# A change to a kernel

A Trainium2 kernel in raw Bass. Each change is traced through the code before it is run; then its result is given, and at the end why.

## The inputs

From the reference program:

~~~python
kernel_name = 'mk_seq_postln_d1_jaxref_r8_9aef4d'
~~~

The reference program's inputs, by name, type and shape:

~~~text
L0_attn_x: float32 [2, 2048, 128]
L0_attn_Wq: float32 [128, 512]
L0_attn_Wk: float32 [128, 512]
L0_attn_Wv: float32 [128, 128]
L0_attn_Wb: float32 [128, 4]
L0_attn_Wg: float32 [128, 128]
L0_attn_Wo: float32 [128, 128]
L0_attn_norm_w: float32 [32]
L0_ffn_gate_w: float32 [8, 128]
L0_ffn_w1: float32 [8, 128, 448]
L0_ffn_w2: float32 [8, 448, 128]
L0_ffn_w3: float32 [8, 128, 448]
~~~

## The kernel

This version passes the check below. Parts that the changes do not touch are left out, as marked.

~~~python
from contextlib import ExitStack
import numpy as np
import concourse.bass as bass
from concourse import mybir
F32 = mybir.dt.float32
F32R = mybir.dt.float32r
BF16 = mybir.dt.bfloat16
I32 = mybir.dt.int32
U32 = mybir.dt.uint32
ALU = mybir.AluOpType
ACT = mybir.ActivationFunctionType
AX = mybir.AxisListType
P = 128
B, S, D = 2, 2048, 128
H, DK, DV = 4, 128, 32
E, F, TOPK = 8, 448, 2
CAP = int(S * TOPK / E * 1.25)
FC, FT = F // P, F % P
HID = 2 * FC + 1
# ... lines 20 to 24 left out
CT = CAP // P
# ... lines 26 to 44 left out
def bank(kind, n, part=0):
# ... lines 46 to 49 left out
def wait(eng, sem, value):
    if isinstance(value, int) and value <= 0:
        return
    eng.wait_ge(sem, value)
def apart(eng):
    eng.nop(nofuse=True)
class Link:
    def __init__(self, eng, sem):
        self.eng, self.sem, self.n, self.off = eng, sem, 0, 0
    def mark(self, ins):
        ins.then_inc(self.sem, 1)
        self.n += 1
        return self.n + self.off
    def until(self, value):
        self.eng.wait_ge(self.sem, value)
    def __call__(self, ins):
        self.until(self.mark(ins))
    def enter(self, step, per_step):
        self.start, self.per, self.off = self.n, per_step, step * per_step
    def leave(self, steps):
        assert self.n - self.start == self.per, (self.n - self.start, self.per)
        self.n, self.off = self.start + self.per * steps, 0
def bc(ap, axis, n):
    shape = list(ap.shape)
    shape.insert(axis, n)
# ... lines 75 to 80 stand in the diff
def fill_of(s):
    i, g = s % 4 - 1, s // 4
    return HID * g + (1 + 2 * i if i >= 0 else 0)
def filled_by(fill):
    i, g = fill % HID, fill // HID
    return 4 * g + (i + 1) // 2, i % 2 == 1
def flipped(k):
    return (XB, slice(0, 512)) if k == 0 else (REST, slice(256, 256 + P))
def build(nc, x, xT, WkT, WqT, Wvb, Wg, Wo, norm_w, gateT, w13_in, w2, out):
    xs_d = nc.dram_tensor("slots_in", (ROWS + SPARE, W), F32, kind="Internal").ap()
    x1_d = nc.dram_tensor("x1_store", (NT * P + 2 * CAP, D), F32, kind="Internal").ap()
    ad_d = nc.dram_tensor("a_diag", (U * 4, 2 * BLK), F32, kind="Internal").ap()
    xi_d = nc.dram_tensor("inv16", (2, U * P, 16), F32, kind="Internal").ap()
    bd_d = nc.dram_tensor("den_store", (2, U, P), F32, kind="Internal").ap()
    def tile_of(rows, t):
        return rows.rearrange("(b t p) d -> p b t d", b=B, p=P)[:, :, t, :]
    ctx = ExitStack()
    with ctx:
        def sb(name, shape, dt=F32):
            return ctx.enter_context(nc.sbuf_tensor(name, shape, dt))
        def sem(name):
            return ctx.enter_context(nc.semaphore(name))
        ps = ctx.enter_context(nc.psum_tensor("ps", [P, 8, 512], F32))
        ident = sb("ident", [P, P])
# ... lines 105 to 123 left out
        spare_y = sb("spare_y", [P, 2, CT])
# ... lines 125 to 207 left out
        w2s = sb("w2s", [P, 2, FC + 1, D])
        xe = sb("xe", [P, 2, CT, W])
# ... lines 210 to 212 left out
        hb = sb("hb", [P, 2, FC + 1, CAP])
        filled_s = sb("filled_s", [P, CT])
        row_m = sb("row_m", [P, CT])
        row_k = sb("row_k", [P, CT])
        row_f = sb("row_f", [P, CT])
        row = sb("row", [P, 2, CT], U32)
        gs = sb("gs", [P, 2, CT])
        x1c = xk[:, 0, 8:12].rearrange("p (a j) d -> p a j d", a=2)
        yo = xk[:, 0, 12:16].rearrange("p (a j) d -> p a j d", a=2)
        ye = xk[:, 1, 0:2 * CT].rearrange("p (a i) d -> p a i d", a=2)
# ... lines 223 to 314 left out
        w2_ld = [sem("w2_ld0"), sem("w2_ld1")]
        wh_ready = sem("wh_ready")
        wl_ready = sem("wl_ready")
        xl_ready = sem("xl_ready")
        xe_ld = [sem("xe_ld0"), sem("xe_ld1")]
        xeT_mm = sem("xeT_mm")
        xeT_ready = sem("xeT_ready")
        h_mm = sem("h_mm")
        hs_ready = sem("hs_ready")
        h_ready = sem("h_ready")
        y_mm = sem("y_mm")
        ye_ready = sem("ye_ready")
        row_ready = sem("row_ready")
        y_back = [sem("y_back0"), sem("y_back1")]
        x1c_ld = [sem("x1c_ld0"), sem("x1c_ld1")]
        cve_ready = sem("cve_ready")
        crstd_ready = sem("crstd_ready")
        yo_ready = sem("yo_ready")
        out_st = [sem("out_st0"), sem("out_st1")]
        rows_ld = [sem(f"rows_ld{g}") for g in range(NP // LG)]
        var_ready = sem("var_ready")
        rstd_ready = sem("rstd_ready")
        scale_ready = sem("scale_ready")
        last_ready = sem("last_ready")
# ... lines 339 to 344 stand in the diff
        @block.sync
        def _(sp):
            part = S // XT_CHUNKS
            def load_xT(k):
                sp.dma_start(xTs[:, :, k * part:(k + 1) * part],
                             xT.rearrange("d (b s) -> d b s", b=B)[:, :, k * part:(k + 1) * part]).then_inc(xT_ld[k], 16)
            sp.dma_start(wkT[:], WkT.rearrange("(h k) d -> k h d", k=DK)).then_inc(wk_ld, 16)
            load_xT(0)
            sp.dma_start(wvb[:], Wvb[:, :]).then_inc(wv_ld, 16)
            sp.dma_start(wqT[:], WqT.rearrange("(h k) d -> k h d", k=DK)).then_inc(w_ld, 16)
            for dst, src in ((wg, Wg), (wo0, Wo), (gt, gateT)):
                sp.dma_start(dst[:], src[:, :]).then_inc(w_ld, 16)
            for h in range(H):
                sp.dma_start(nw[h * DV:(h + 1) * DV, :], norm_w.rearrange("(d o) -> d o", o=1)).then_inc(w_ld, 16)
            for k in range(1, XT_CHUNKS):
                load_xT(k)
            x_rows = x.rearrange("(b t p) d -> p b t d", b=B, p=P)
            for k in range(2):
                half = slice(k * NP // 2, (k + 1) * NP // 2)
                for b in range(B):
                    sp.dma_start(xk[:, b, half, :], x_rows[:, b, half, :]).then_inc(xk_ld[k], 16)
            blocks = ad_d.rearrange("b (k x) -> (b k) x", x=BLK)[:, 0:512].rearrange("b (r c) -> b r c", c=32)[:, :, 0:16]
            diagonal = ad_d.rearrange("b (r x) -> (b r) x", x=33)[:, 0:1].rearrange("(u p) o -> p u o", u=U)
            def send_inverse(n):
# ... lines 369 to 383 left out
                wait(sp, ab_ld, 16 * n)
                wait(sp, ss_ld, 16 * n)
                for k in range(4):
                    sp.dma_start(ad_d[k::4, 0:1024].rearrange("u (r c) -> r u c", c=32),
                                 A[32 * k:32 * k + 32, n % 3, :, 32 * k:32 * k + 32]).then_inc(a_st, 16)
            def load_blocks(n):
                wait(sp, c2_out, n)
                sp.wait_ge(den_st, 16 * n + 16)
                sp.dma_start(denb[:], bd_d[n % 2].rearrange("u (k r) -> (u k) r", r=16)).then_inc(den_ld, 16)
                sp.wait_ge(a_st, 64 * n + 64)
                sp.dma_start(ab[:].rearrange("p (r c) -> p r c", c=16), blocks).then_inc(ab_ld, 16)
                wait(sp, sq_out, n - 1)
                sp.dma_start(ssd[:, n % 2, :].unsqueeze(2), diagonal, allow_slow_non_contiguous=True).then_inc(ss_ld, 16)
            def store_x1(p):
                sp.wait_ge(x1_ready, p + 1)
                sp.dma_start(tile_of(x1_d[0:NT * P], p), x1[:, p % 2, :, 0, 0:D]).then_inc(x1_st[p % 2], 16)
            for p in range(NP + LAST):
                at(load_blocks, p - 1)
                at(send_inverse, p - 2)
                at(load_inverse, p - 2)
                at(store_x1, p - 5)
                at(send_blocks, p)
            xs_n = xs_d[0:ROWS, :].rearrange("(n p i) d -> n p i d", p=P, i=CT)
            def load_weights(n, e, par):
# ... lines 408 to 414 stand in the diff
                             ).then_inc(w2_ld[par], 16)
            def load_slots(n, par):
                wait(sp, xeT_mm, n - 1)
                wait(sp, row_ready, n - 1)
                sp.dma_start(xe[:, par], xs_n[bass.ds(n, 1)].rearrange("o p i d -> p (o i) d")).then_inc(xe_ld[par], 16)
            def load_unit(n, e, par):
                load_weights(n, e, par)
                load_slots(n, par)
            def load_c(c, par):
                wait(sp, yo_ready, c - 1)
                sp.dma_start(x1c[:, par], x1_d[0:NT * P].rearrange("(t p) d -> p t d", p=P)
                             [:, bass.ds(2 * c, 2), :]).then_inc(x1c_ld[par], 16)
            def store_c(c, par):
                sp.wait_ge(yo_ready, c + 1)
                sp.dma_start(out.rearrange("(t p) d -> p t d", p=P)[:, bass.ds(2 * c, 2), :],
                             yo[:, par]).then_inc(out_st[par], 16)
            load_weights(0, 0, 0)
            load_weights(1, 1, 1)
            sp.wait_ge(scat[0], 64 * (NP // 2))
            sp.wait_ge(scat[1], 64 * (NP // 2))
            sp.wait_ge(x1_st[0], 16 * (NP // 2))
            sp.wait_ge(x1_st[1], 16 * (NP // 2))
            load_slots(0, 0)
            load_slots(1, 1)
            with sp.Fori(0, E // 2 - 1) as i:
                for par in range(2):
# ... lines 441 to 468 stand in the diff
                             rows_l[:, tiles_of(g), :]).then_inc(last_st, 16)
            for par in range(2):
                sp.wait_ge(out_st[par], 16 * NC // 4)
            sp.wait_ge(last_st, 16 * NP // LG)
        @block.tensor
        def _(pe):
            mm = nc.tensor.matmul
            def free_bank(kind, n, part=0):
                i = PLACE[kind, n, part] - 3
                if i >= 0:
                    old, m, k = FILLS[i]
                    done, per = emptied[old]
                    pe.wait_ge(done, per * m + k + 1)
                return PLACE[kind, n, part] % 3
            def have_x(n):
                pe.wait_ge(xT_ld[n * XT_CHUNKS // NP], 16)
            def setup_keys():
                pe.wait_ge(wk_ld, 16)
                for h in range(H):
                    last = mm(ps[:, LV, D * h:D * h + D], wkT[:, h, :], wkT[:, h, :], start=True, stop=True)
                last.then_inc(setup_mm, 1)
            def setup_rest():
                pe.wait_ge(w_ld, 16 * (4 + H))
                for h in range(H):
                    last = mm(ps[:, ZA, D * h:D * h + D], wqT[:, h, :], wkT[:, h, :], start=True, stop=True)
                last.then_inc(setup_mm, 1)
                pe.wait_ge(consts_dve, 1)
                mm(ps[:, MB, 0:E], avg[:], gt[:], start=True, stop=True).then_inc(setup_mm, 1)
# ... lines 497 to 500 left out
                mm(ps[:, OB, 256:256 + E], woT[:], rx[:, D:XW], start=True, stop=True).then_inc(setup_mm, 1)
            def keys(n, g):
                have_x(n)
                to = free_bank("y", n, g)
                for k in range(2):
                    last = mm(ps[:, to, 256 * k:256 * k + 256].rearrange("p (b t) -> p b t", b=B),
                              Mk[:, 2 * g + k, :], xTs[:, :, cols(n)], start=True, stop=True)
                last.then_inc(fill_mm, 1)
            def values(n):
                to = free_bank("v", n)
                for b in range(B):
                    mm(ps[:, to, P * b:P * b + P], xTs[:, b, cols(n)], wvb[:, 0:H * DV], start=True, stop=True)
                mm(ps[0:H, to, 256:512].rearrange("p (b t) -> p b t", b=B), wvb[:, H * DV:VW], xTs[:, :, cols(n)],
                   start=True, stop=True).then_inc(fill_mm, 1)
            def key_key(n, b):
                pe.wait_ge(y_free, 2 * n + 2)
                to = free_bank("kk", n, b)
                mm(ps[:, to, :], xTs[:, b, cols(n)], y[:, n % 3, b].rearrange("p h t -> p (h t)"),
                   start=True, stop=True).then_inc(fill_mm, 1)
            def queries(n, g):
# ... lines 521 to 523 left out
                for k in range(2):
                    last = mm(ps[:, to, 256 * k:256 * k + 256].rearrange("p (b t) -> p b t", b=B),
                              Nq[:, 2 * g + k, :], xTs[:, :, cols(n)], start=True, stop=True)
                last.then_inc(fill_mm, 1)
            def key_query(n, b):
                pe.wait_ge(gq_out, 2 * n + 2)
                to = free_bank("kq", n, b)
                mm(ps[:, to, :], xTs[:, b, cols(n)], gq[:, n % 2, b].rearrange("p h t -> p (h t)"),
                   start=True, stop=True).then_inc(fill_mm, 1)
            def gate_in(n):
                to = free_bank("g", n)
                mm(ps[:, to, 0:2 * P].rearrange("p (b t) -> p b t", b=B), wg[:], xTs[:, :, cols(n)],
                   start=True, stop=True).then_inc(fill_mm, 1)
            def z_32(n):
                pe.wait_ge(xh_out, n + 1)
                wait(pe, t128_out, n)
                apart(pe)
                for u in range(U):
                    for k in range(4):
                        s = slice(32 * k, 32 * k + 32)
                        last = mm(ps[s, LV, 16 * u:16 * u + 16], A[s, n % 3, u, s], xh[s, n % 2, u, :],
                                  start=True, stop=True)
                last.then_inc(z32_mm, 1)
            def w_32(n):
                pe.wait_ge(z32_out, n + 1)
                apart(pe)
                for u in range(U):
                    for k in range(4):
                        s = slice(32 * k, 32 * k + 32)
                        last = mm(ps[s, LV, 256 + 16 * u:256 + 16 * u + 16], xi[s, n % 2, u, :], z32[s, u, :],
                                  start=True, stop=True)
                last.then_inc(w32_mm, 1)
            def z_64(n):
                pe.wait_ge(x32_out, n + 1)
                apart(pe)
                for u in range(U):
                    for m in range(2):
                        s, t = slice(64 * m, 64 * m + 32), slice(64 * m + 32, 64 * m + 64)
                        last = mm(ps[s, LV, 32 * u:32 * u + 32], A[t, n % 3, u, s], x32T[t, n % 2, u, :],
                                  start=True, stop=True)
                last.then_inc(z64_mm, 1)
            def w_64(n):
                pe.wait_ge(z64_out, n + 1)
                apart(pe)
                for u in range(U):
                    for m in range(2):
                        s = slice(64 * m, 64 * m + 32)
                        last = mm(ps[s, LV, 256 + 32 * u:256 + 32 * u + 32], x32[s, u, :], z64[s, u, :],
                                  start=True, stop=True)
                last.then_inc(w64_mm, 1)
            def z_128(n):
                pe.wait_ge(tdiag_out, n + 1)
                pe.wait_ge(t64_out, n + 1)
                apart(pe)
                for h in range(H):
                    for b in range(B):
                        u, s = H * b + h, slice(64 * b, 64 * b + 64)
                        last = mm(ps[s, LV, 64 * h:64 * h + 64], A[64:128, n % 3, u, 0:64], TT[64:128, u, 64:128],
                                  start=True, stop=True)
                last.then_inc(z128_mm, 1)
            def w_128(n):
# ... lines 585 to 587 left out
                apart(pe)
                for h in range(H):
                    for b in range(B):
                        s = slice(64 * b, 64 * b + 64)
                        last = mm(ps[s, LV, 256 + 64 * h:256 + 64 * h + 64], x64[s, h, :], z128[s, h, :],
                                  start=True, stop=True)
                last.then_inc(w128_mm, 1)
            def state_keys(p):
# ... lines 596 to 600 left out
                apart(pe)
                for b in range(B):
                    for h in range(H):
                        last = mm(ps[DV * h:DV * h + DV, CB, P * b:P * b + P], Zs[:, b, DV * h:DV * h + DV],
# ... lines 605 to 611 left out
            def deltas(p):
                pe.wait_ge(r_out, p + 1)
                pe.wait_ge(t128_out, p + 1)
                apart(pe)
                for u in range(U):
                    b, h = u // H, u % H
                    last = mm(ps[DV * h:DV * h + DV, CB, P * b:P * b + P], R[:, u, :], TT[:, u, :],
# ... lines 619 to 625 left out
            def state_queries(p):
                wait(pe, orms_out, p)
                apart(pe)
                for b in range(B):
                    for h in range(H):
                        mm(ps[DV * h:DV * h + DV, OB, P * b:P * b + P], Zs[:, b, DV * h:DV * h + DV],
                           gq[:, p % 2, b, h, :], start=(b == 0), stop=False, skip_group_check=True)
            def new_state(p):
# ... lines 634 to 639 left out
                for b in range(B):
                    last = mm(ps[:, ZA, P * b:P * b + P], xk[:, b, p, :],
# ... lines 642 to 644 left out
            def outputs(p):
                pe.wait_ge(d_out, p + 1)
                pe.wait_ge(pt_out, 2 * p + 2)
                apart(pe)
                for u in range(U):
                    b, h = u // H, u % H
                    last = mm(ps[DV * h:DV * h + DV, OB, P * b:P * b + P], dl[:, u, :], PT[:, p % 2, u, :],
                              start=False, stop=True, skip_group_check=True)
                last.then_inc(o_mm, 1)
            def head_sums(p):
                pe.wait_ge(o_out, p + 1)
                mm(ps[:, OB, 256:512], heads[:], osq[:], start=True, stop=True).then_inc(sum_mm, 1)
            def project_x(p):
# ... lines 658 to 661 left out
                for b in range(B):
                    mm(ps[:, MB, XW * b:XW * b + XW], xTs[:, b, cols(p)], rx[:], start=(b == 0), stop=False,
                       skip_group_check=True)
            def project(p):
                pe.wait_ge(og_out, p + 1)
                for b in range(B):
                    last = mm(ps[:, MB, XW * b:XW * b + XW], og[:, P * b:P * b + P], wox[:], start=False, stop=True,
                              skip_group_check=True)
                last.then_inc(proj_mm, 1)
            def count(p):
                if p:
                    mm(ps[:, ZA, 256:256 + B * E], rest[:], M[:, 1 - p % 2].rearrange("p b e -> p (b e)"),
# ... lines 674 to 676 left out
                mm(ps[:, ZA, 256:256 + B * E], tri[:], M[:, p % 2].rearrange("p b e -> p (b e)"),
# ... lines 678 to 688 left out
                at(w_128, p - 4)
                at(gate_in, p - 3)
                at(queries, p - 3, 0)
                at(deltas, p - 4)
                at(state_queries, p - 4)
                at(queries, p - 3, 1)
                at(turn_deltas, p - 4)
                at(key_key, p - 1, 1)
                if p == 1:
                    setup_rest()
                at(count, p - 5)
                at(z_32, p - 3)
                at(outputs, p - 4)
                at(project_x, p - 4)
                at(keys, p, 0)
                at(w_32, p - 3)
                at(new_state, p - 4)
                at(key_query, p - 3, 0)
                at(z_64, p - 3)
                at(head_sums, p - 4)
                at(state_keys, p - 3)
                at(keys, p, 1)
                at(w_64, p - 3)
# ... lines 712 to 718 stand in the diff
                                               xe[:, par, i, 0:D], ident[:])
                last.then_inc(xeT_mm, 1)
            def hidden(n, par):
                pe.wait_ge(wl_ready, 2 * n + 2)
                pe.wait_ge(xl_ready, 2 * n + 2)
                wh = w13h[:, par].rearrange("p k f -> p (k f)")
                wl = w13l[:, par].rearrange("p k f -> p (k f)")
                for s in range(8):
                    c1, c3, g = chunks_of(s)
                    cols = slice(HALF * g, HALF * g + HALF)
                    for k, c in enumerate((c1, c3)):
                        if c is None:
                            continue
                        fill = fill_of(s) + k
                        old, m = (fill - 5, n) if fill >= 5 else (10 + fill if fill < 4 else 9, n - 1)
                        group, first = filled_by(old)
                        if first:
                            wait(pe, hs_ready, 8 * m + group + 1)
                        else:
                            wait(pe, h_ready, 8 * m + group + 1)
                        for t, (w_, x_) in enumerate(((wh, xeTh), (wh, xeTl), (wl, xeTh))):
                            last = mm(ps[:, HB[fill % 5], 0:HALF], w_[:, P * c:P * c + P], x_[:, par, cols],
                                      start=(t == 0), stop=(t == 2))
                    last.then_inc(h_mm, 1)
# ... lines 743 to 758 stand in the diff
                flip(n + 1, 1 - par)
                down(n, par)
            flip(0, 0)
            for par in range(2):
                unit(par, par)
            with pe.Fori(1, B * E // 2 - 1) as i:
                for par in range(2):
                    unit(2 * i + par, par)
            hidden(B * E - 2, 0)
            flip(B * E - 1, 1)
            down(B * E - 2, 0)
            hidden(B * E - 1, 1)
            down(B * E - 1, 1, ahead=False)
        @block.scalar
        def _(act):
            link = Link(act, link_act)
            af = nc.scalar.activation
            nc.scalar.preload_act_table_set("natural_log_exp_and_others")
            def filled(kind, n, part=0):
                act.wait_ge(fill_mm, PLACE[kind, n, part] + 1)
                return PLACE[kind, n, part] % 3
            def keys_out(n, g):
                src = filled("y", n, g)
                wait(act, ks_mm, n - 2)
                af(y[:, n % 3, :, 2 * g:2 * g + 2, :].rearrange("p b h t -> p h b t"),
                   ps[:, src, :].rearrange("p (h b t) -> p h b t", h=2, b=B), ACT.Copy).then_inc(y_free, 1)
            def values_out(n):
                src = filled("v", n)
                wait(act, den_st, 16 * (n - 1))
                af(eb[:, n % 2], ps[0:H, src, 256:512], ACT.Exp, scale=-1.0).then_inc(den_out, 1)
                wait(act, vk_out, n - 1)
                af(V[:, n % 2], ps[:, src, 0:256].rearrange("p (b c) -> p b c", b=B), ACT.Copy).then_inc(v_out, 1)
            def key_key_out(n, b):
                src = filled("kk", n, b)
                wait(act, z128_mm, n - 2)
                af(A[:, n % 3, H * b:H * b + H, :], ps[:, src, :].rearrange("p (h t) -> p h t", h=H),
                   ACT.Copy).then_inc(a_out, 1)
            def queries_out(n, g):
                src = filled("gq", n, g)
                wait(act, o_mm, n - 1)
                af(gq[:, n % 2, :, 2 * g:2 * g + 2, :].rearrange("p b h t -> p h b t"),
                   ps[:, src, :].rearrange("p (h b t) -> p h b t", h=2, b=B), ACT.Copy).then_inc(gq_out, 1)
            def gate_out(n):
                src = filled("g", n)
                wait(act, silu_out, n)
                af(G[:], ps[:, src, 0:2 * P], ACT.Copy)
                af(eg[:], ps[:, src, 0:2 * P], ACT.Exp, scale=-1.0).then_inc(g_out, 1)
            def gate_sigmoid(n):
                act.wait_ge(g_out, n + 1)
                link(af(lsg[:], eg[:], ACT.Ln, bias=one[:]))
                af(sg[:], lsg[:], ACT.Exp, scale=-1.0).then_inc(sg_out, 1)
            def key_norms(n):
                act.wait_ge(ss_ld, 16 * n + 16)
                wait(act, vk_out, n - 1)
                link(af(lns[:], ssd[:, n % 2], ACT.Ln, bias=tiny[:]))
                af(sq[:, n % 2], lns[:], ACT.Exp, scale=0.5).then_inc(sq_out, 1)
            def deltas_out(p):
                act.wait_ge(dT_mm, p + 1)
                af(dT[:], ps[:, CB, 0:256].rearrange("p (b t) -> p b t", b=B), ACT.Copy).then_inc(dT_out, 1)
            def deltas_turned(p):
                act.wait_ge(tr2_mm, p + 1)
                wait(act, o_mm, p)
                af(dl[:].rearrange("p u d -> p (u d)"), ps[:, CB, 256:512], ACT.Copy).then_inc(d_out, 1)
            def t_diag(n):
                act.wait_ge(x32_out, n + 1)
                wait(act, dT_mm, n)
                for k in range(4):
                    s = slice(32 * k, 32 * k + 32)
                    last = af(TT[s, :, 32 * k:32 * k + 32], x32T[s, n % 2], ACT.Copy)
                last.then_inc(tdiag_out, 1)
            def x64_diag(n):
                wait(act, w128_mm, n)
                for b in range(B):
                    for k in range(2):
                        s = slice(32 * k, 32 * k + 32)
                        last = af(x64[64 * b + 32 * k:64 * b + 32 * k + 32, :, 32 * k:32 * k + 32],
                                  x32[s, H * b:H * b + H, :], ACT.Copy)
                last.then_inc(x64_act, 1)
            def z128_copy(n):
                act.wait_ge(z128_mm, n + 1)
                wait(act, w128_mm, n)
                af(z128[:], ps[:, LV, 0:256].rearrange("p (h c) -> p h c", h=H), ACT.Copy).then_inc(z128_out, 1)
            def t128_copy(n):
                act.wait_ge(w128_mm, n + 1)
                for b in range(B):
                    last = af(TT[0:64, H * b:H * b + H, 64:128],
                              ps[64 * b:64 * b + 64, LV, 256:512].rearrange("p (h c) -> p h c", h=H), ACT.Copy,
                              scale=-1.0)
                last.then_inc(t128_out, 1)
            def outputs_out(p):
                act.wait_ge(o_mm, p + 1)
                wait(act, og_out, p)
                af(osq[:], ps[:, OB, 0:2 * P], ACT.Square)
                af(o[:], ps[:, OB, 0:2 * P], ACT.Copy).then_inc(o_out, 1)
            def head_norms(p):
                act.wait_ge(sum_mm, p + 1)
                link(af(oln[:], ps[:, OB, 256:512], ACT.Ln, scale=1.0 / DV, bias=eps[:]))
                af(orms[:], oln[:], ACT.Exp, scale=-0.5).then_inc(orms_out, 1)
            def x1_rstd(p):
                act.wait_ge(ve_out, p + 1)
                link(af(vl[:], ve[:], ACT.Ln))
                af(rstd[:], vl[:], ACT.Exp, scale=-0.5).then_inc(rstd_out, 1)
            def softmax(p):
                act.wait_ge(nm_out, p + 1)
                for j in range(2):
                    last = af(e8[:, j, :], v8[:, j, :], ACT.Exp, scale=rstd[:, j:j + 1], bias=nm[:, j:j + 1],
# ... lines 865 to 867 left out
            af(Mk[:].rearrange("p h d -> p (h d)"), ps[:, LV, :], ACT.Copy).then_inc(setup_act, 1)
            for p in range(NP + LAST):
# ... lines 870 to 883 left out
                at(t_diag, p - 5)
                at(head_norms, p - 6)
                at(keys_out, p - 2, 0)
                at(keys_out, p - 2, 1)
                at(x64_diag, p - 5)
                at(values_out, p - 2)
                if p == 2:
                    act.wait_ge(consts_dve, 1)
                    act.wait_ge(setup_mm, 2)
                    af(Nq[:].rearrange("p h d -> p (h d)"), ps[:, ZA, :], ACT.Copy, scale=SCALE).then_inc(setup_act, 1)
                    act.wait_ge(consts_pool, 1)
                if 2 <= p < 4:
                    for k in range((p - 2) * XS_ZEROS // 2, (p - 1) * XS_ZEROS // 2):
                        act.dma_start(xs_d[k * 8 * P:(k + 1) * 8 * P, :].rearrange("(p r) d -> p (r d)", p=P),
                                      zeros[:]).then_inc(xs_zero, 16)
            def turn(n, par):
                act.wait_ge(xeT_mm, n + 1)
                wait(act, h_mm, 8 * (n - 1))
                for k, to in ((1, slice(512, CAP)), (0, slice(0, 512))):
                    at, cols = flipped(k)
                    af(xeTh[:, par, to], ps[:, at, cols], ACT.Copy).then_inc(xeT_ready, 1)
            def gate(n, s):
                act.wait_ge(h_mm, 8 * n + s + 1)
                wait(act, h_ready, 8 * n + s - 3)
# ... lines 908 to 920 stand in the diff
                af(w13h[:, par, k, :], w13[:, par, k, :], ACT.Copy).then_inc(wh_ready, 1)
            def gates_of(n, par, ahead):
                for s in range(8):
                    gate(n, s)
                    if ahead and s in (2, 5):
                        w_high(n + 1, 1 - par, s // 3)
            w_high(0, 0, 0)
            w_high(0, 0, 1)
            turn(0, 0)
            for n in range(2):
                gates_of(n, n, True)
                turn(n + 1, 1 - n)
                y_out(n, n)
            with act.Fori(1, B * E // 2 - 1) as i:
                for par in range(2):
                    n = 2 * i + par
                    gates_of(n, par, True)
                    turn(n + 1, 1 - par)
                    y_out(n, par)
            gates_of(B * E - 2, 0, True)
            turn(B * E - 1, 1)
            y_out(B * E - 2, 0)
            gates_of(B * E - 1, 1, False)
            y_out(B * E - 1, 1)
            def normal(g):
                act.wait_ge(scale_ready, g + 1)
                for t in range(LG):
                    rows = rows_l[:, LG * g + t, :]
                    last = af(rows, rows, ACT.Identity, scale=rstd_l[:, g % 2, t:t + 1], bias=off_l[:, g % 2, t:t + 1])
                last.then_inc(last_ready, 1)
            nc.scalar.preload_act_table_set("natural_log_exp_and_others")
            for g in range(NP // LG):
                act.wait_ge(var_ready, g + 1)
                wait(act, scale_ready, g - 1)
                link(af(ln_l[:, g % 2], ve_l[:, g % 2], ACT.Ln))
                af(rstd_l[:, g % 2], ln_l[:, g % 2], ACT.Exp, scale=-0.5).then_inc(rstd_ready, 1)
# ... lines 957 to 960 left out
        def _(dve):
# ... lines 962 to 969 left out
            v.memset(hb[0:FT, :, FC, :], 0.0)
            v.memset(w2s[0:FT, :, FC, :], 0.0)
# ... lines 972 to 982 left out
            for k in range(2 * CT):
                v.tensor_scalar(spare_y[:, k // CT, k % CT:k % CT + 1], pcol[:], float(NT * P + P * k), None, ALU.add)
# ... lines 985 to 1077 left out
            def normalise(p):
# ... lines 1079 to 1083 left out
                apart(dve)
# ... lines 1085 to 1092 left out
            def experts(p):
                dve.wait_ge(top_out, p + 1)
                apart(dve)
# ... lines 1096 to 1139 left out
                at(keys_read, p - 4)
                at(gated_values, p - 5)
                at(t64_copy, p - 4)
                at(gated_out, p - 5)
                at(x64_turned, p - 4)
                at(residues, p - 4)
                at(scale_blocks, p - 2)
                at(normalise, p - 5)
                at(masked, p - 4, 1)
                at(experts, p - 5)
                at(inverse_in, p - 3)
                at(offsets, p - 5)
                at(x1_out, p - 5)
                at(z32_copy, p - 3)
                at(place, p - 5)
            def moments(src):
                for j in range(2):
                    last = v.bn_stats(bst[:, j, :], src[:, j, :])
                link(last)
                apart(dve)
                for j in range(2):
                    last = v.bn_aggr(mv[:, j, :], bst[:, j, :])
                link(last)
                return v.tensor_scalar(ve[:], mv[:, :, 1], EPS, None, ALU.add)
# ... lines 1164 to 1170 stand in the diff
                v.tensor_tensor(hb[rows_, par, c, HALF * g:HALF * g + HALF], ps[rows_, at, 0:HALF], hs[rows_, s % 4, :],
                                ALU.mult).then_inc(h_ready, 1)
            def rows(n, par):
                dve.wait_ge(xe_ld[par], 8 * n + 16 - 8 * par)
                v.tensor_scalar(filled_s[:], xe[:, par, :, D], 0.0, None, ALU.is_gt)
                link(v.scalar_tensor_tensor(out=row_m[:], in0=xe[:, par, :, D], scalar=-1.0, in1=spare_y[:, par],
                                            op0=ALU.add, op1=ALU.subtract))
                link(v.tensor_tensor(row_k[:], row_m[:], filled_s[:], ALU.mult))
                link(v.tensor_tensor(row_f[:], row_k[:], spare_y[:, par], ALU.add))
                wait(dve, y_back[par], CT * (8 * n - 8 * par))
                v.tensor_copy(gs[:, par, :], xe[:, par, :, D + 1])
                v.tensor_copy(row[:, par, :], row_f[:]).then_inc(row_ready, 1)
            def w_low(n, par, k):
                dve.wait_ge(wh_ready, 2 * n + k + 1)
                wait(dve, h_mm, 8 * (n - 1))
                v.tensor_tensor(w13l[:, par, k, :], w13[:, par, k, :], w13h[:, par, k, :].bitcast(F32),
                                ALU.subtract).then_inc(wl_ready, 1)
            def x_low(n, par):
                for k, cols in ((1, slice(512, CAP)), (0, slice(0, 512))):
                    dve.wait_ge(xeT_ready, 2 * n + 2 - k)
                    at, turned = flipped(k)
                    v.tensor_tensor(xeTl[:, par, cols], ps[:, at, turned], xeTh[:, par, cols].bitcast(F32),
                                    ALU.subtract).then_inc(xl_ready, 1)
            def unit(n, par, ahead=True):
                rows(n, par)
                for s in range(8):
                    gated(n, par, s)
                    if ahead and s in (2, 5):
                        w_low(n + 1, 1 - par, s // 3)
                if ahead:
                    x_low(n + 1, 1 - par)
            def combine(c, par):
                dve.wait_ge(x1c_ld[par], 8 * c + 16 - 8 * par)
                moments(x1c[:, par]).then_inc(cve_ready, 1)
            def normed(c, par):
                dve.wait_ge(crstd_ready, c + 1)
                wait(dve, out_st[par], 8 * c - 8 * par)
                for j in range(2):
                    last = v.tensor_scalar(yo[:, par, j, :], x1c[:, par, j, :], mv[:, j, 0:1], rstd_c[:, j:j + 1],
                                           ALU.subtract, ALU.mult)
                last.then_inc(yo_ready, 1)
            w_low(0, 0, 0)
            w_low(0, 0, 1)
            x_low(0, 0)
            unit(0, 0)
            unit(1, 1)
            with dve.Fori(1, E // 2) as i:
                link.enter(i - 1, 6)
                for par in range(2):
# ... lines 1220 to 1240 stand in the diff
                wait(dve, last_ready, g - 1)
                v.scalar_tensor_tensor(out=off_l[:, g % 2], in0=mv_l[:, g % 2, :, 0], scalar=-1.0, in1=rstd_l[:, g % 2],
                                       op0=ALU.mult, op1=ALU.mult).then_inc(scale_ready, 1)
            for g in range(NP // LG):
                dve.wait_ge(rows_ld[g], 16)
                for t in range(LG):
                    last = v.bn_stats(bst_l[:, t, :], rows_l[:, LG * g + t, :])
                link(last)
                apart(dve)
                for t in range(LG):
                    last = v.bn_aggr(mv_l[:, g % 2, t, :], bst_l[:, t, :])
                link(last)
                v.tensor_scalar(ve_l[:, g % 2], mv_l[:, g % 2, :, 1], EPS, None, ALU.add).then_inc(var_ready, 1)
                if g:
                    offset(g - 1)
            offset(NP // LG - 1)
        @block.gpsimd
        def _(pool):
            link = Link(pool, link_pool)
            g = nc.gpsimd
            g.memset(zeros[:], 0.0).then_inc(consts_pool, 1)
            for t, fill in ((ident, 0.0), (upper, 1.0), (id16, 0.0), (heads, 1.0)):
                last = g.memset(t[:], fill)
            link(last)
# ... lines 1265 to 1280 left out
            def solve(n):
# ... lines 1282 to 1287 left out
                apart(pool)
                g.tensor_copy(xs[:, 1], xs[:, 0].rearrange("p r c -> p c r")).then_inc(solved, 1)
            def scatter(p):
                pool.wait_ge(slot_ready, p + 1)
                if p == 0:
                    pool.wait_ge(xs_zero, 16 * XS_ZEROS)
                apart(pool)
                for j in range(2):
                    for k in range(TOPK):
                        to = slot[:, p % 2, 2 * j + k:2 * j + k + 1]
                        g.indirect_dma_start(out=xs_d[:, :], out_offset=bass.IndirectOffsetOnAxis(ap=to, axis=0),
                                             in_=x1[:, p % 2, j, k, :], in_offset=None).then_inc(scat[p % 2], 16)
            def silu_of(n):
                pool.wait_ge(sg_out, n + 1)
                wait(pool, og_out, n - 1)
                g.tensor_tensor(silu[:, n % 2], G[:], sg[:], ALU.mult).then_inc(silu_out, 1)
            def scaled_values(n):
                pool.wait_ge(sq_out, n + 1)
                pool.wait_ge(v_out, n + 1)
                wait(pool, r_out, n - 1)
                g.tensor_tensor(Vk[:, n % 2], V[:, n % 2].rearrange("p j (h d) -> p (j h) d", h=H),
                                bc(sq[:, n % 2], 2, DV), ALU.mult).then_inc(vk_out, 1)
            for p in range(NP + LAST):
                at(solve, p)
# ... lines 1312 to 1324 stand in the diff
            def c_rstd(c):
                pool.wait_ge(cve_ready, c + 1)
                g.tensor_tensor(rstd_c[:], ve[:], minus_half[:], ALU.pow).then_inc(crstd_ready, 1)
            send_back(0, 0)
            send_back(1, 1)
# ... lines 1330 to 1339 stand in the diff
    from concourse.bass_utils import run_bass_kernel_spmd
    x = np.ascontiguousarray(L0_attn_x).reshape(B * S, D)
    arrays = {
        "x": x, "xT": np.ascontiguousarray(x.T),
        "WkT": np.ascontiguousarray(np.asarray(L0_attn_Wk).T), "WqT": np.ascontiguousarray(np.asarray(L0_attn_Wq).T),
        "Wvb": np.ascontiguousarray(np.concatenate([np.asarray(L0_attn_Wv), np.asarray(L0_attn_Wb)], axis=1)),
        "Wg": np.ascontiguousarray(L0_attn_Wg),
        "Wo": np.ascontiguousarray(L0_attn_Wo),
        "norm_w": np.ascontiguousarray(L0_attn_norm_w),
        "gateT": np.ascontiguousarray(np.asarray(L0_ffn_gate_w).T),
        "w13_in": np.ascontiguousarray(np.concatenate([np.asarray(L0_ffn_w1), np.asarray(L0_ffn_w3)[..., FC * P:],
                                                       np.asarray(L0_ffn_w3)[..., 0:FC * P]], axis=2)),
        "w2": np.ascontiguousarray(L0_ffn_w2),
    }
    nc = bacc.Bacc("TRN2", target_bir_lowering=False, num_devices=1)
    args = [nc.dram_tensor(n, a.shape, F32, kind="ExternalInput").ap() for n, a in arrays.items()]
    out = nc.dram_tensor("result", (B * S, D), F32, kind="ExternalOutput").ap()
    build(nc, *args, out)
    r = run_bass_kernel_spmd(nc, [arrays], core_ids=[0])
    return r.results[0]["result"].reshape(B, S, D)
~~~

## The check

Each version is built for the chip and then run in the instruction-level simulator with its race detector on. The run must end, and the outputs must be finite and agree with the reference within bounds. A version can fail by a data race, a semaphore race, a deadlock, NaN or inf, wrong values, a read of memory that it has not written, or a refusal by the build. The simulator fills memory that was never written with NaN and refuses most reads of bytes that still belong to an earlier tile. The race detector takes semaphore waits and drains, with what follows from them, as order. Queue order serves between TensorE's matmuls and transposes, except in the row-tile case below; on another engine it does not order a compute instruction's write after an earlier compute instruction's read, whatever the distance. It also counts as data races, when nothing orders them, two engines on one PSUM bank and 32-partition quadrant, reads included; two matmuls from different row tiles of one tiling mode into one bank and quadrant; and two Pool instructions in which different Q7 cores both read or both write the same 16 partitions, the cores being counted from each operand's start partition. A wait on an engine's compute instruction covers its earlier compute instructions. Most reads of SBUF or PSUM bytes last written under another tensor's name are refused, padding included.

## Change 1, to the kernel above

~~~diff
--- before.py
+++ after.py
@@ -75,6 +75,7 @@
     return ap.unsqueeze(axis).to_broadcast(shape)
 HB = (1, 2, 3, 4, 5)
 XB, YB, REST = 0, 6, 7
+YT = 3
 def chunks_of(s):
     i, g = s % 4 - 1, s // 4
     return (i, FC + 1 + i, g) if i >= 0 else (FC, None, g)
@@ -339,6 +340,8 @@
         last_st = sem("last_st")
         def tiles_of(g):
             return slice(LG * g, LG * g + LG)
+        def result_at(i):
+            return ps[:, YB, P * i:P * i + P] if i < YT else ps[:, REST, P * (i - YT):P * (i - YT) + P]
         block = ctx.enter_context(nc.Block())
         def cols(n):
             return slice(n * P, n * P + P)
@@ -408,7 +411,7 @@
                 wait(sp, wl_ready, 2 * (n - 1))
                 sp.dma_start(w13[:, par].rearrange("p k f -> p (k f)"),
                              w13_in[bass.ds(e, 1)].rearrange("o p f -> p (o f)")).then_inc(ew_ld[par], 16)
-                wait(sp, y_mm, n - 1)
+                wait(sp, y_mm, 2 * (n - 1))
                 sp.dma_start(w2s[:, par, 0:FC], w2[bass.ds(e, 1), 0:FC * P].rearrange("o (c p) d -> p (o c) d", p=P)
                              ).then_inc(w2_ld[par], 16)
                 sp.dma_start(w2s[FT:P, par, FC], w2[bass.ds(e, 1), FC * P:F].rearrange("o p d -> p (o d)")
@@ -441,28 +444,27 @@
                     load_unit(2 * i + par + 2, 2 * i + par + 2, par)
             load_unit(E, 0, 0)
             load_unit(E + 1, 1, 1)
+            load_unit(E + 2, 2, 0)
             sp.wait_ge(y_back[0], 16 * CT * E // 2)
             sp.wait_ge(y_back[1], 16 * CT * E // 2)
             load_c(0, 0)
+            load_unit(E + 3, 3, 1)
             load_c(1, 1)
-            load_unit(E + 2, 2, 0)
-            load_unit(E + 3, 3, 1)
-            load_c(2, 0)
-            store_c(0, 0)
             with sp.Fori(1, E // 2 - 1) as i:
                 for par in range(2):
                     load_unit(E + 2 * i + par + 2, 2 * i + par + 2, par)
-                    load_c(2 * i + par + 1, 1 - par)
-                    store_c(2 * i + par - 1, 1 - par)
-            load_c(E - 1, 1)
-            store_c(E - 3, 1)
+                    load_c(2 * i + par, par)
+                    store_c(2 * i + par - 2, par)
+            for par in range(2):
+                load_c(E - 2 + par, par)
+                store_c(E - 4 + par, par)
             store_c(E - 2, 0)
-            store_c(E - 1, 1)
             sp.wait_ge(y_back[0], 16 * CT * E)
             sp.wait_ge(y_back[1], 16 * CT * E)
             for g in range(NP // LG):
                 sp.dma_start(rows_l[:, tiles_of(g), :], x1_d[S:2 * S, :].rearrange("(t p) d -> p t d", p=P)
                              [:, tiles_of(g), :]).then_inc(rows_ld[g], 16)
+            store_c(E - 1, 1)
             for g in range(NP // LG):
                 sp.wait_ge(last_ready, g + 1)
                 sp.dma_start(out[S:2 * S, :].rearrange("(t p) d -> p t d", p=P)[:, tiles_of(g), :],
@@ -712,7 +714,7 @@
             def flip(n, par):
                 pe.wait_ge(xe_ld[par], 8 * n + 16 - 8 * par)
                 wait(pe, xl_ready, 2 * n)
-                wait(pe, ye_ready, n - 1)
+                wait(pe, ye_ready, CT * (n - 1))
                 for i in range(CT):
                     at, cols = flipped(i // 4)
                     last = nc.tensor.transpose(ps[:, at, cols.start + P * (i % 4):cols.start + P * (i % 4) + P],
@@ -743,16 +745,17 @@
             def down(n, par, ahead=True):
                 pe.wait_ge(h_ready, 8 * n + 4)
                 pe.wait_ge(w2_ld[par], 2 * (8 * n + 16 - 8 * par))
-                wait(pe, ye_ready, n)
+                wait(pe, ye_ready, CT * n)
                 for i in range(CT):
                     if i == HALF // P:
                         pe.wait_ge(h_ready, 8 * n + 8)
-                    if i == 4 and ahead:
+                    if i == YT and ahead:
                         pe.wait_ge(xl_ready, 2 * n + 3)
                     for c in range(FC + 1):
-                        last = mm(ps[:, YB + i // 4, P * (i % 4):P * (i % 4) + P], hb[:, par, c, P * i:P * i + P],
-                                  w2s[:, par, c, :], start=(c == 0), stop=(c == FC))
-                last.then_inc(y_mm, 1)
+                        last = mm(result_at(i), hb[:, par, c, P * i:P * i + P], w2s[:, par, c, :],
+                                  start=(c == 0), stop=(c == FC))
+                    if i in (YT - 1, CT - 1):
+                        last.then_inc(y_mm, 1)
             pe.wait_ge(slot_ready, NP)
             def unit(n, par):
                 hidden(n, par)
@@ -908,13 +911,13 @@
                 src, to = (slice(0, P), slice(0, P)) if s % 4 else (slice(0, FT), slice(FT, P))
                 af(hs[to, s % 4, :], ps[src, HB[fill_of(s) % 5], 0:HALF], ACT.Silu).then_inc(hs_ready, 1)
             def y_out(n, par):
-                act.wait_ge(y_mm, n + 1)
                 wait(act, y_back[par], CT * (8 * n - 8 * par))
                 act.wait_ge(row_ready, n + 1)
                 for i in range(CT):
-                    last = af(ye[:, par, i, :], ps[:, YB + i // 4, P * (i % 4):P * (i % 4) + P], ACT.Identity,
-                              scale=gs[:, par, i:i + 1])
-                last.then_inc(ye_ready, 1)
+                    if i in (0, YT):
+                        act.wait_ge(y_mm, 2 * n + 1 + i // YT)
+                    af(ye[:, par, i, :], result_at(i), ACT.Identity,
+                       scale=gs[:, par, i:i + 1]).then_inc(ye_ready, 1)
             def w_high(n, par, k):
                 act.wait_ge(ew_ld[par], 8 * n + 16 - 8 * par)
                 wait(act, h_mm, 8 * (n - 1))
@@ -1164,7 +1167,7 @@
             def gated(n, par, s):
                 dve.wait_ge(hs_ready, 8 * n + s + 1)
                 if s == 0:
-                    wait(dve, y_mm, n - 1)
+                    wait(dve, y_mm, 2 * (n - 1))
                 c, c3, g = chunks_of(s)
                 rows_ = slice(0, P) if c3 else slice(FT, P)
                 at = HB[(fill_of(s) + (1 if c3 else 0)) % 5]
@@ -1220,21 +1223,27 @@
                     unit(2 * i + par, par)
             link.leave(E // 2 - 1)
             unit(E, 0)
+            unit(E + 1, 1)
             combine(0, 0)
-            unit(E + 1, 1)
+            unit(E + 2, 0)
             normed(0, 0)
             combine(1, 1)
-            with dve.Fori(1, E // 2 - 1) as i:
-                link.enter(i - 1, 10)
+            unit(E + 3, 1)
+            normed(1, 1)
+            combine(2, 0)
+            with dve.Fori(2, E // 2 - 1) as i:
+                link.enter(i - 2, 10)
                 for par in range(2):
                     unit(E + 2 * i + par, par)
-                    normed(2 * i + par - 1, 1 - par)
-                    combine(2 * i + par, par)
-            link.leave(E // 2 - 2)
+                    normed(2 * i + par - 2, par)
+                    combine(2 * i + par - 1, 1 - par)
+            link.leave(E // 2 - 3)
             for par in range(2):
                 unit(2 * E - 2 + par, par, ahead=(par == 0))
-                normed(E - 3 + par, 1 - par)
-                combine(E - 2 + par, par)
+                normed(E - 4 + par, par)
+                combine(E - 3 + par, 1 - par)
+            normed(E - 2, 0)
+            combine(E - 1, 1)
             normed(E - 1, 1)
             def offset(g):
                 dve.wait_ge(rstd_ready, g + 1)
@@ -1312,13 +1321,15 @@
                 at(scaled_values, p)
                 at(scatter, p - 3)
                 at(silu_of, p - 1)
-            def send_back(n, par):
+            def send_back(n, par, c=None):
                 pool.wait_ge(row_ready, n + 1)
-                pool.wait_ge(ye_ready, n + 1)
                 wait(pool, y_back[par], CT * (8 * n - 8 * par))
                 wait(pool, y_back[1 - par], CT * (8 * n + 8 * par))
-                apart(pool)
                 for i in range(CT):
+                    if i == 3 and c is not None:
+                        c_rstd(c)
+                    pool.wait_ge(ye_ready, CT * n + i + 1)
+                    apart(pool)
                     g.indirect_dma_start(out=x1_d[:, :], in_=ye[:, par, i, :], in_offset=None,
                                          out_offset=bass.IndirectOffsetOnAxis(ap=row[:, par, i:i + 1], axis=0),
                                          compute_op=ALU.add).then_inc(y_back[par], 16)
@@ -1330,10 +1341,12 @@
             with pool.Fori(1, E // 2) as i:
                 for par in range(2):
                     send_back(2 * i + par, par)
-            with pool.Fori(0, E // 2) as i:
+            send_back(E, 0)
+            send_back(E + 1, 1, c=0)
+            with pool.Fori(1, E // 2) as i:
                 for par in range(2):
-                    send_back(E + 2 * i + par, par)
-                    c_rstd(2 * i + par)
+                    send_back(E + 2 * i + par, par, c=2 * i + par - 1)
+            c_rstd(E - 1)
 def kernel(L0_attn_x, L0_attn_Wq, L0_attn_Wk, L0_attn_Wv, L0_attn_Wb, L0_attn_Wg, L0_attn_Wo, L0_attn_norm_w,
            L0_ffn_gate_w, L0_ffn_w1, L0_ffn_w2, L0_ffn_w3):
     import concourse.bacc as bacc
~~~

### Trace

1. Hunks in order.
 - `YT = 3` and `result_at(i)`: i 0-2 go to bank 6 columns 0-383; i 3-4 go to bank 7 columns 0-255.
 - `load_weights` waits on `y_mm` at `2 * (n - 1)`.
 - SP order: `load_unit(E + 2)` moves before the `y_back` waits, `load_c`/`store_c` are re-paired, and `store_c(E - 1, 1)` comes after the `rows_l` loads.
 - `flip` and `down` wait on `ye_ready` in units of CT = 5; `y_mm` is incremented at i = 2 and i = 4.
 - `y_out`: one `ye_ready` per tile, with two `y_mm` waits.
 - `gated`: `y_mm` at `2 * (n - 1)`.
 - DVE: `combine` and `normed` move one unit later.
 - Pool: `send_back` waits per tile and holds `c_rstd(c)` before i = 3.

2. Sizes: CAP = 2048*2/8*1.25 = 640, CT = 5, FC = 3, FT = 64; there are 16 units. `flipped(1)` uses bank 7 columns 256-383. `result_at(4)` ends at column 255, so the columns are disjoint. Each result has 128 fp32 columns inside one bank.

3. Does PE write bank 7 in `down(n)` while ACT or DVE still reads the flipped part there? `turn(n+1)` and `x_low(n+1)` both take k = 1 first. `xl_ready` is 2n+2 after `x_low(n)`, so the k = 1 subtraction of unit n+1 makes it 2n+3, and it had itself waited for ACT's `xeT_ready` at 2n+3. `if i == YT and ahead: pe.wait_ge(xl_ready, 2 * n + 3)` stands before the first bank 7 matmul, which is now i = 3. For n = 15, `ahead=False`, but `hidden(15)` waited on `xl_ready` 32, which covers every read.

4. Can ACT read bank 6 while PE writes it? `y_mm` is 2n+1 after i = 2 and 2n+2 after i = 4. `y_out` waits `2 * n + 1 + i // YT`: 2n+1 at i = 0 and 2n+2 at i = 3. While ACT reads bank 6, PE writes bank 7. The next `down(n+1)` waits on `ye_ready` 5(n+1), and `flip(n+2)`, which writes banks 0 and 7, waits on `CT * (n + 1)`. Numbers: flip(2) needs 5, all of `y_out(0)`; flip(15) needs 70, all of `y_out(13)`. `y_out(14)` reads bank 7 only after `down(14)`, later on PE. DVE's bank 7 read lies before the bank 7 matmuls, hence before ACT's read of the results. No pair of engines meets in a bank.

5. Does `start=True` at i = 3 or 4 harm a group in bank 7? By the Trainium skill's PSUM page, `first_mm` clears bits, not data. The transpose there is finished and read, and group 3 is complete before group 4 starts.

6. Reuse of w2s and hb: `load_weights(n)` and `gated(n, par, 0)` need `down(n-2)` finished, which is `y_mm` = 2(n-1). For n = 2 that is 2, for n = 15 it is 28. Both agree.

7. ye, row, gs: scatter i of unit n waits on `CT * n + i + 1`, the increment of the ACT instruction that wrote `ye[:, par, i, :]`. `y_out(n)` rewrites ye after `CT * (8 * n - 8 * par)`; n = 2 gives 80 = 5 DMAs of 16, all of unit 0. `rows(n)` has the same wait before writing gs and row. The accumulating DMAs of different units stay apart through both `y_back` waits: n = 9 needs 320 on parity 1 and 400 on parity 0, which are units 1, 3, 5, 7 and 0, 2, 4, 6, 8.

8. DVE sequence by hand: unit 8, 9, combine 0, unit 10, normed 0, combine 1, unit 11, normed 1, combine 2; loop i = 2 only: unit 12, normed 2, combine 3, unit 13, normed 3, combine 4; unit 14, normed 4, combine 5, unit 15, normed 5, combine 6, normed 6, combine 7, normed 7. Each occurs once. The link count per trip is 3 in each `rows` and 2 in each `combine`, so 10, matching `link.enter(i - 2, 10)`; `leave(1)` matches one trip.

9. mv, ve, bst and rstd_c are single. Is `normed(c)` always before `combine(c+1)`? Yes by step 8. DVE order alone does not protect a write after a read, but `link(last)` after `bn_stats` waits on a later DVE instruction and so covers the reads of mv and rstd_c by `normed(c)` before `bn_aggr` writes. bst was last read by `bn_aggr`, which is itself linked. ve is read by Pool before `crstd_ready`, which `normed(c)` awaited. Pool writes rstd_c for c+1 only after `cve_ready` c+2, behind that link.

10. Could Pool stall inside `send_back`? `send_back(9+c, c)` stops before i = 3 for `combine(c)`, which sits behind unit 9+c on DVE. Does that unit need these scatters? `rows(9+c)` needs unit 7+c's scatters, which need `combine(c-2)`, earlier on DVE. `y_out(9+c)` needs unit 7+c too. `x_low(10+c)` needs `flip(10+c)`, which needs `y_out(8+c)`, which needs unit 6+c. No cycle. For c = 6, unit 15, `combine(6)` needs `load_c(6)`, which needs `normed(4)`.

11. SP by hand: loads 8, 9, 10; y_back 320 twice; load_c 0; load 11; load_c 1; load 12, load_c 2, store 0; load 13, load_c 3, store 1; load 14, load_c 4, store 2; load 15, load_c 5, store 3; load_c 6, store 4; load_c 7, store 5; store 6. Load 11 needs `y_mm` 20, `down(9)`, which needs `x_low(10)` inside unit 9, before `combine(0)`. load_c 2 needs `normed(0)`, after unit 10, which needs load 11, already issued. Load 13 is needed by unit 12; the preceding load_c 2 and store 0 need only `normed(0)`. Middle: load_c 4 needs `yo_ready` 3, `normed(2)`, which needs store 0 through `out_st[0]` 16. Load 15, needed by unit 14, waits on `down(13)` and follows load_c 4. Last: load_c 7 needs `normed(5)`, whose `out_st[1]` 32 comes from stores 1 and 3. All waits are met.

12. x1c: `load_c(c)` waits on `yo_ready` c-1, which is `normed(c-2)`, the last reader. yo: `normed(c)` waits on the store of c-2. load_c 0 reads batch 0 rows only after units 0-7 have landed. A `combine` wait on `x1c_ld` cannot be met by a later load, since that load waits on the `normed` behind it.

13. `store_c(7)` now follows the `rows_l` loads, so `normed(7)` may still read x1c and write yo while those loads land. Does `rows_l` share bytes with `xk[:, 0, 8:16]`? Its definition is left out. In the passing version yo was still being stored, unwaited, when those loads were issued; an overlap with yo or x1c cannot be excluded from the printed lines. The final `out_st` waits still count 64 each.

14. Pool's new neighbours: `c_rstd` writes rstd_c in SBUF; the DMAs read ye and row. No shared bytes and no PSUM operand.

15. Weighing: no printed line gives a race, a cycle or a wrong count. The riskiest new access is the bank 7 matmul at i = 3, closed by `pe.wait_ge(xl_ready, 2 * n + 3)`; the hidden layout of `rows_l` is the remaining doubt. The forecast is a pass.

Verdict before the run: it passes the check (chance of passing: 86 in 100).

### Result

The version passed the check. It also gave the right result on a Trainium2 chip.

## Why change 1 passed

A near version failed with a data race:

~~~text
PsumBankConflict: PSUM bank conflict (core 0): Activation READ(ps) and the earlier PE WRITE(ps) both use PSUM bank 6, partitions 0-31, and nothing orders them: the earlier instruction is PE instruction #2844 and engine Activation is only synchronized with PE instructions through #2834.
Prior Instruction I-4450 :  PE Matmult out=[dt.float32@ps_set+3456:[[4096, 128], [1, 128]]] in=[dt.float32@w2s_set+128:[[1024, 128], [1, 128]], dt.float32@hb_set+1024:[[5120, 128], [1, 128]]] start_tensor_calc=False stop_tensor_calc=False tile_size=(128, 128) tile_position=(0, 0) 
[cut]
~~~

From that version to this one (the hunks that bear on the fault; 2 others are left out):

~~~diff
--- before.py
+++ after.py
@@ -76,4 +76,5 @@
 HB = (1, 2, 3, 4, 5)
 XB, YB, REST = 0, 6, 7
+YT = 3
 def chunks_of(s):
     i, g = s % 4 - 1, s // 4
@@ -340,4 +341,6 @@
         def tiles_of(g):
             return slice(LG * g, LG * g + LG)
+        def result_at(i):
+            return ps[:, YB, P * i:P * i + P] if i < YT else ps[:, REST, P * (i - YT):P * (i - YT) + P]
         block = ctx.enter_context(nc.Block())
         def cols(n):
@@ -747,10 +750,11 @@
                     if i == HALF // P:
                         pe.wait_ge(h_ready, 8 * n + 8)
-                    if i == 4 and ahead:
+                    if i == YT and ahead:
                         pe.wait_ge(xl_ready, 2 * n + 3)
                     for c in range(FC + 1):
-                        last = mm(ps[:, YB + i // 4, P * (i % 4):P * (i % 4) + P], hb[:, par, c, P * i:P * i + P],
-                                  w2s[:, par, c, :], start=(c == 0), stop=(c == FC))
-                    last.then_inc(y_mm, 1)
+                        last = mm(result_at(i), hb[:, par, c, P * i:P * i + P], w2s[:, par, c, :],
+                                  start=(c == 0), stop=(c == FC))
+                    if i in (YT - 1, CT - 1):
+                        last.then_inc(y_mm, 1)
             pe.wait_ge(slot_ready, NP)
             def unit(n, par):
@@ -911,6 +915,7 @@
                 act.wait_ge(row_ready, n + 1)
                 for i in range(CT):
-                    act.wait_ge(y_mm, CT * n + i + 1)
-                    af(ye[:, par, i, :], ps[:, YB + i // 4, P * (i % 4):P * (i % 4) + P], ACT.Identity,
+                    if i in (0, YT):
+                        act.wait_ge(y_mm, 2 * n + 1 + i // YT)
+                    af(ye[:, par, i, :], result_at(i), ACT.Identity,
                        scale=gs[:, par, i:i + 1]).then_inc(ye_ready, 1)
             def w_high(n, par, k):
~~~

The easiest place to break is tile-by-tile overlap: `y_out` reads PSUM results while `down` still writes later tiles of the same unit. The rule, from the PSUM page and repeated in the message, is that two engines may not be in one bank and quadrant unordered, even at disjoint columns.

The near version kept tiles 0 to 3 in bank 6 and let Activation go after each one with `act.wait_ge(y_mm, CT * n + i + 1)`. Its message names a matmul output at `ps_set+3456` = 6*512 + 384, and `hb_set+1024` = 640 + 384, so tile 3, c = 1, parity 0. Activation was ordered only through #2834, before #2844. The message does not give the Activation operand; it is likely a read of one of tiles 0 to 2.

Here `result_at` puts tiles 0 to 2 in bank 6 and 3 to 4 in bank 7. `if i in (YT - 1, CT - 1)` increments once per bank, and `2 * n + 1 + i // YT` holds each bank's first read until PE has finished that bank. Refilling waits on `CT * n` in `down` and on `CT * (n - 1)` in `flip`. The earlier start in bank 7 is covered by `if i == YT and ahead`, whose `xl_ready` value 2n+3 follows the reads of the transposed columns there.

The trace in hindsight. The forecast was right. Step 4 decided it: counts 2n+1 and 2n+2 at bank ends, so Activation drains bank 6 while PE fills bank 7. Step 3 closed the other half with 2n+3. Recounted: 5 and 70 for `flip`, 320 and 400 for `y_back`, 10 links per trip, `y_mm` 20 and 28, the SP and DVE orders. Step 13 rested on the left-out `rows_l` definition; the clean run settles that doubt for the race detector, since no race was reported after `store_c(E - 1, 1)` moved.

To carry over. When a PSUM hand-off is split into per-tile signals, map each tile to its bank and check that the consumer's wait covers the producer's last write to that whole bank, and that refills wait for the last read of it.
